# A change to a kernel

A Trainium2 kernel in Tile. Each change is traced through the code before it is run; then its result is given, and at the end why.

## The inputs

From the reference program:

~~~python
kernel_name = 'mk_decoder_postln_d2_seqx_r4_9e67c5'
~~~

The reference program's inputs, by name, type and shape:

~~~text
x: float32 [16, 128, 256]
ctx_1024: float32 [16, 128, 256]
fside_BxSxS2_0: float32 [16, 128, 128]
mask_SxS2_ik0: int32 [128, 128]
L0_attn_gate_norm_w: float32 [256]
L0_attn_gate_w: float32 [8, 256]
L0_attn_shared_gate_w: float32 [1024, 256]
L0_attn_shared_down_w: float32 [256, 512]
L0_attn_expert_gate_w: float32 [8, 1024, 256]
L0_attn_expert_down_w: float32 [8, 256, 512]
L0_xattn_Wq: float32 [256, 256]
L0_xattn_bq: float32 [256]
L0_xattn_Wk: float32 [256, 256]
L0_xattn_bk: float32 [256]
L0_xattn_Wv: float32 [256, 256]
L0_xattn_bv: float32 [256]
L0_xattn_Wo: float32 [256, 256]
L0_xattn_bo: float32 [256]
L0_xattn_distance_scaling: float32 []
L0_ffn_kernel: float32 [256, 256]
L0_ffn_bias: float32 [256]
L0_ffn_a: float32 [256, 16]
L0_ffn_b: float32 [16, 256]
L1_attn_norm_w: float32 [256]
L1_attn_in_proj_w: float32 [256, 1288]
L1_attn_conv_w: float32 [768, 4]
L1_attn_conv_b: float32 [768]
L1_attn_dt_bias: float32 [8]
L1_attn_A_log: float32 [8]
L1_attn_D: float32 [8]
L1_attn_ssm_norm_w: float32 [512]
L1_attn_out_proj_w: float32 [512, 256]
L1_attn_scorer_w1: float32 [256, 64]
L1_attn_scorer_w2: float32 [64, 1]
L1_attn_summ_w: float32 [256, 64]
L1_attn_q_w: float32 [256, 64]
L1_attn_k_w: float32 [64, 64]
L1_attn_v_w: float32 [64, 256]
L1_attn_gate_w: float32 [512, 256]
L1_xattn_W_q: float32 [256, 1024]
L1_xattn_W_k: float32 [256, 1024]
L1_xattn_W_v: float32 [256, 1024]
L1_xattn_W_o: float32 [1024, 256]
L1_ffn_gate_w: float32 [8, 256]
L1_ffn_w_gate: float32 [8, 1024, 256]
L1_ffn_w_up: float32 [8, 1024, 256]
L1_ffn_w_down: float32 [8, 256, 1024]
~~~

## The kernel

This version passes the check below. Parts that the changes do not touch are left out, as marked.

~~~python
from contextlib import ExitStack
from types import SimpleNamespace
import concourse.bass as bass
import concourse.tile as tile
from concourse import mybir
from concourse.masks import make_identity
F32 = mybir.dt.float32
F16 = mybir.dt.float16
BF16 = mybir.dt.bfloat16
I32 = mybir.dt.int32
U32 = mybir.dt.uint32
AF = mybir.ActivationFunctionType
ALU = mybir.AluOpType
AX = mybir.AxisListType
PSUM = bass.MemoryType.PSUM
DRAM = bass.MemoryType.DRAM
P = 128
NB = 16
D = 256
KD = D // P
MAGIC = 12582912.0
class Kernel:
    def __init__(self, tc, ins, ctx):
        self.tc, self.nc, self.ins = tc, tc.nc, ins
        nc = self.nc
        self.const = ctx.enter_context(tc.tile_pool(name="const", bufs=1))
# ... lines 27 to 45 left out
        self.iota = self.new(self.const, [P, 64], F32, "iota")
# ... lines 47 to 50 left out
    def new(self, pool, shape, dtype, tag, bufs=None):
        return pool.tile(shape, dtype, name=tag, tag=tag, bufs=bufs)
    def load(self, pool, name, shape, src=None, rearr=None, **kw):
        t = self.new(pool, shape, F32, name)
        src = self.ins[name] if src is None else src
        self.nc.sync.dma_start(t, src.rearrange(rearr, **kw) if rearr else src)
        return t
    def rows(self, pool, name, n):
        t = self.new(pool, [P, n], F32, name)
        self.nc.sync.dma_start(t, self.ins[name].partition_broadcast(P))
        return t
    def rsqrt(self, pool, out, sums, scale, eps, tag):
        n = out.shape[-1]
        t = self.new(pool, [P, n], F32, tag)[: out.shape[0]]
        self.nc.gpsimd.tensor_scalar(t, sums, scale, eps, ALU.mult, ALU.add)
        return self.nc.gpsimd.tensor_tensor(out, t, self.mhalf[: out.shape[0], :n], ALU.pow)
    def layernorm(self, pool, out, r):
        nc = self.nc
        st = self.new(pool, [P, 6], F32, "ln_st")
        nc.vector.bn_stats(st, r)
        mv = self.new(pool, [P, 2], F32, "ln_mv")
        nc.vector.bn_aggr(mv, st)
        rs = self.new(pool, [P, 1], F32, "ln_rs")
        self.rsqrt(pool, rs, mv[:, 1:2], 1.0, 1e-5, "ln_t")
        nc.vector.tensor_scalar(out, r, mv[:, 0:1], rs, ALU.subtract, ALU.mult)
    def transposed(self, ps, dst, tiles, tag, scale=None):
        nc = self.nc
        for k in range(dst.shape[1]):
            pt = self.new(ps, [P, 512], F32, tag)
            for i, t in enumerate(tiles):
                nc.tensor.transpose(pt[:, i * P:(i + 1) * P], t[:, k * P:(k + 1) * P], self.ident)
            n = len(tiles) * P
            if scale is not None:
                nc.vector.tensor_scalar(dst[:, k, :], pt[:, :n], scale[:, k:k + 1], None, ALU.mult)
            else:
                nc.scalar.copy(dst[:, k, :], pt[:, :n])
NE = 8
CAP = 320
FF = 512
PAIR = 2 * CAP
NT = NE * CAP // P
QW = D // 2 + 4
def stage0(K, ahead):
    tc, nc = K.tc, K.nc
    x = K.x
    with ExitStack() as ctx:
        wp = ctx.enter_context(tc.tile_pool(name="s0_w", bufs=2))
        keep = ctx.enter_context(tc.tile_pool(name="s0_keep", bufs=1))
        work = ctx.enter_context(tc.tile_pool(name="s0_work", bufs=2))
        small = ctx.enter_context(tc.tile_pool(name="s0_small", bufs=4))
        dram = ctx.enter_context(tc.tile_pool(name="s0_dram", bufs=1, space=DRAM))
        ps = ctx.enter_context(tc.tile_pool(name="s0_ps", bufs=2, space=PSUM))
        for b in range(NB):
            nc.sync.dma_start(x[b], K.ins["x"][b])
        xT = [K.new(work, [P, 5, FF], F32, "m_h")[:, :4, :].rearrange("p (k j) n -> p k (j n)", k=KD) for _ in range(2)]
        for i in range(2):
            nc.sync.dma_start(
                xT[i], K.ins["xT"].rearrange("(k p) n -> p k n", p=P)[:, :, i * NB // 2 * P:(i + 1) * NB // 2 * P],
            )
        magic = K.new(keep, [P, 1], F32, "magic")
        nc.vector.memset(magic, MAGIC)
        parts = K.new(keep, [P, 2], F32, "parts")
        nc.vector.memset(parts[:, 0:1], 1.0 / (D * 2 * FF))
        nc.vector.memset(parts[:, 1:2], 1.0 / (D * FF))
        def weights(e):
            w = K.new(wp, [P, 3, 4 * D], F32, "w", bufs=3)
            nc.sync.dma_start(w[:, :2, :], K.ins["w_gate"][e].rearrange("(k p) n -> p k n", p=P))
            nc.sync.dma_start(
                w[:, 2, :].rearrange("p (k n) -> p k n", n=D), K.ins["w_down"][e].rearrange("(k p) n -> p k n", p=P),
            )
            wf = w.rearrange("p k n -> p (k n)")
            gate, down = slice(0, 2 * 4 * D), slice(2 * 4 * D, 3 * 4 * D)
            acc = K.new(small, [P, 2], F32, "w_acc")
            q = K.new(wp, [P, 3, 4 * D], BF16, "q", bufs=6)
            qf = q.rearrange("p k n -> p (k n)")
            nc.scalar.activation(qf[:, gate], wf[:, gate], AF.Abs, accum_out=acc[:, 0:1])
            nc.vector.tensor_reduce(acc[:, 1:2], wf[:, down], AX.X, ALU.add, apply_absolute_value=True)
            tot = K.new(ps, [P, 2], F32, "ps_o")
            nc.tensor.matmul(tot, K.ones, acc, start=True, stop=True)
            mean = K.new(small, [P, 2], F32, "w_mean")
            nc.vector.tensor_tensor(mean, tot, parts, ALU.mult)
            nc.vector.tensor_scalar(mean, mean, 1e-5, None, ALU.max)
            s = K.new(small, [P, 2], F32, "w_s")
            nc.vector.reciprocal(s, mean)
            back = K.new(small, [P, 2], F32, "w_back", bufs=10)
            nc.vector.tensor_scalar(back, mean, 1.0 / 127.0, None, ALU.mult)
            nc.scalar.activation(wf[:, gate], wf[:, gate], AF.Identity, scale=s[:, 0:1], bias=magic)
            nc.scalar.activation(wf[:, down], wf[:, down], AF.Identity, scale=s[:, 1:2], bias=magic)
            nc.vector.tensor_scalar(qf, wf, MAGIC, 1.0, ALU.subtract, ALU.min)
            nc.vector.tensor_scalar(qf, qf, -1.0, None, ALU.max)
            return q, q[:, 2, :].rearrange("p (k n) -> p k n", n=D), back
        ss = K.new(keep, [P, NB], F32, "ss")
        am = K.new(keep, [P, NB], F32, "am")
        for b in range(NB):
            junk = K.new(work, [P, FF], F32, "m_sg", bufs=3)[:, :D]
            nc.scalar.activation(junk, x[b], AF.Square, accum_out=ss[:, b:b + 1])
            nc.vector.tensor_reduce(am[:, b:b + 1], x[b], AX.X, ALU.max, apply_absolute_value=True)
        shared = weights(NE)
        rs_bit = K.new(keep, [P, NB], F32, "rs_bit")
        K.rsqrt(small, rs_bit, ss, 1.0 / D, 1e-8, "rs_t")
        rs_gate = K.new(keep, [P, NB], F32, "rs_gate")
        K.rsqrt(small, rs_gate, ss, 1.0 / D, 1e-6, "rs_t")
        a = K.new(keep, [P, NB], F32, "a")
        nc.vector.tensor_tensor(a, am, rs_bit, ALU.mult)
# ... lines 155 to 160 left out
        for b in range(NB):
            t = K.new(work, [P, FF], F32, "m_sg", bufs=3)[:, :D]
            nc.vector.tensor_scalar(t, x[b], rs_bit[:, b:b + 1], sc[:, b:b + 1], ALU.mult, ALU.mult)
            nc.vector.tensor_scalar(xq[:, b, :D // 2].bitcast(BF16), t, MAGIC, MAGIC, ALU.add, ALU.subtract)
        nc.vector.tensor_copy(xq[:, :, D // 2:D // 2 + 1].bitcast(F32), a.unsqueeze(2))
        gw = K.load(keep, "gate_wT", [P, KD, NE], rearr="(k p) e -> p k e", p=P)
        gn = K.load(keep, "gate_norm_w", [P, KD], rearr="(k p) -> p k", p=P)
        for k in range(KD):
            nc.vector.tensor_scalar(gw[:, k, :], gw[:, k, :], gn[:, k:k + 1], None, ALU.mult)
        lg_ps = K.new(ps, [P, NB, NE], F32, "ps_o")
        for b in range(NB):
            i = b % (NB // 2)
            for k in range(KD):
# ... lines 174 to 176 left out
                )
        W3 = [P, NB, NE]
        def over(v):
            return v.unsqueeze(2).to_broadcast(W3)
# ... lines 181 to 183 left out
        order = K.new(keep, [P, NE], F32, "order")
        nc.gpsimd.iota(
            order, pattern=[[-1, NE]], base=NE, channel_multiplier=0, allow_small_or_imprecise_dtypes=True,
        )
        is_k = []
        left = pr
        for k in range(2):
# ... lines 191 to 196 left out
            nc.vector.tensor_tensor(t, t, over(best), ALU.is_equal)
            is_k.append(t)
            if k == 0:
                left = K.new(keep, W3, F32, "left")
# ... lines 201 to 203 left out
        nc.vector.scalar_tensor_tensor(sel, pr, 0.0, sel, ALU.is_gt, ALU.mult)
        first = K.new(keep, [P, NE, NB], F32, "first")
        nc.vector.memset(first, 1.0)
        nc.vector.memset(first[:, :, 0:1], 0.0)
        sel_e = sel.rearrange("p b e -> p e b")
        sofar = K.new(keep, [P, NE, NB], F32, "sofar")
        nc.vector.tensor_copy(sofar, sel_e)
        run = K.new(keep, [P, NE, NB], F32, "run")
        nc.vector.tensor_tensor_scan(
            run.rearrange("p e b -> p (e b)"), first.rearrange("p e b -> p (e b)"),
            sofar.rearrange("p e b -> p (e b)"), 0.0, ALU.mult, ALU.add,
        )
        nc.vector.tensor_tensor(run, run, sofar, ALU.subtract)
        cum = K.new(ps, [P, NE, NB], F32, "ps_o")
        nc.tensor.matmul(cum, K.upper, sofar, start=True, stop=False)
        nc.tensor.matmul(cum, K.ones, run, start=False, stop=True)
        pos = K.new(keep, W3, F32, "pos")
        nc.vector.tensor_copy(pos, cum.rearrange("p e b -> p b e"))
        kept = K.new(keep, W3, F32, "kept")
        nc.vector.tensor_scalar(kept, pos, float(CAP), None, ALU.is_le)
        nc.vector.tensor_tensor(kept, kept, sel, ALU.mult)
        wk = K.new(keep, W3, F32, "wk")
        nc.vector.tensor_tensor(wk, pr, kept, ALU.mult)
        at = K.new(keep, [P, NE], F32, "at")
        jump = K.new(keep, [P, NE], F32, "jump")
        for e in range(NE):
            nc.vector.memset(at[:, e:e + 1], float(PAIR * (e // 2) + 2 * P * (e % 2) - 1))
            nc.vector.memset(jump[:, e:e + 1], float(64 if e % 2 else 2 * P))
        row = K.new(keep, W3, F32, "row")
        nc.vector.tensor_scalar(row, pos, 2.0 * P, None, ALU.is_gt)
        nc.vector.tensor_tensor(row, row, jump.unsqueeze(1).to_broadcast(W3), ALU.mult)
        nc.vector.tensor_tensor(row, row, pos, ALU.add)
        nc.vector.tensor_tensor(row, row, at.unsqueeze(1).to_broadcast(W3), ALU.add)
        nc.vector.tensor_tensor(row, row, kept, ALU.mult)
        y_dram = K.new(dram, [NE * CAP, D], F32, "y_dram")
        xq_dram = K.new(dram, [NB * P, QW], I32, "xq_dram")
        nc.sync.dma_start(xq_dram.rearrange("(b p) c -> p b c", p=P), xq)
        place = K.new(keep, [P, P], BF16, "place")
        nc.gpsimd.iota(
            place, pattern=[[1, P]], base=0, channel_multiplier=0, allow_small_or_imprecise_dtypes=True,
        )
        number = K.new(keep, [P, 2, NB], BF16, "number")
        nc.gpsimd.iota(
            number[:, 0, :], pattern=[[0, NB]], base=0, channel_multiplier=1, allow_small_or_imprecise_dtypes=True,
        )
        nc.gpsimd.iota(
            number[:, 1, :], pattern=[[P, NB]], base=0, channel_multiplier=0, allow_small_or_imprecise_dtypes=True,
        )
        who = K.new(ps, [P, 2, NT], F32, "ps_o")
        idx, wt = [], []
        for k in range(2):
            t = K.new(small, W3, F32, "pick", bufs=2)
            nc.vector.tensor_tensor(t, is_k[k], row, ALU.mult)
            f = K.new(small, [P, NB], F32, "idx_f")
            nc.vector.tensor_reduce(f, t, AX.X, ALU.add)
            i = K.new(keep, [P, NB], U32, f"idx{k}")
            nc.vector.tensor_copy(i, f)
            t = K.new(small, W3, F32, "pick", bufs=2)
            nc.vector.tensor_tensor(t, is_k[k], wk, ALU.mult)
            w = K.new(keep, [P, NB], F32, f"wt{k}")
            nc.vector.tensor_reduce(w, t, AX.X, ALU.add)
            idx.append(i)
            wt.append(w)
            lost = K.new(small, [P, NB], F32, "lost")
            nc.vector.tensor_scalar(lost, w, 0.0, float(NT * P), ALU.is_equal, ALU.mult)
            nc.vector.tensor_tensor(lost, lost, f, ALU.add)
            i = K.new(small, [P, NB], I32, "row_i")
            nc.vector.tensor_copy(i, lost)
            j = K.new(small, [P, 2, NB], I32, "row_j")
            nc.vector.tensor_scalar(j[:, 0, :], i, P - 1, None, ALU.bitwise_and)
            nc.vector.tensor_scalar(j[:, 1, :], i, 7, None, ALU.logical_shift_right)
            jb = K.new(small, [P, 2, NB], BF16, "row_b")
# ... lines 276 to 280 left out
            )
            in_tile = K.new(work, [P, NB, NT], BF16, "in_tile", bufs=1)
            nc.vector.tensor_tensor(
                in_tile, place[:, :NT].unsqueeze(1).to_broadcast([P, NB, NT]),
                jb[:, 1, :].unsqueeze(2).to_broadcast([P, NB, NT]), ALU.is_equal,
            )
            named = K.new(work, [P, NB, 2, NT], BF16, "named", bufs=1)
            for i in range(2):
                nc.vector.tensor_tensor(
                    named[:, :, i, :], in_tile, number[:, i, :].unsqueeze(2).to_broadcast([P, NB, NT]), ALU.mult,
                )
            for b in range(NB):
                nc.tensor.matmul(
                    who, at_place[:, b, :], named[:, b, :, :],
                    start=(k == 0 and b == 0), stop=(k == 1 and b == NB - 1),
                )
        whose = K.new(keep, [P, NT], F32, "whose")
        nc.vector.tensor_copy(whose, who[:, 0, :])
        nc.vector.tensor_tensor(whose, whose, who[:, 1, :], ALU.add)
        token = K.new(keep, [P, NT], U32, "token")
        nc.vector.tensor_copy(token, whose)
        def first(tiles, rows, factor, bg, bd):
            T = len(tiles)
            xqT = K.new(work, [P, 10, P], BF16, "xqT")
            for t0 in range(0, T, 4):
                n = min(4, T - t0)
                pt = K.new(ps, [P, 8, P], BF16, "ps_t")
                for t in range(n):
                    for k in range(KD):
                        nc.tensor.transpose(pt[:, 2 * t + k, :], rows(t0 + t)[:, k * P:(k + 1) * P], K.identb)
                nc.scalar.copy(xqT[:, 2 * t0:2 * (t0 + n), :], pt[:, :2 * n, :])
            s1 = K.new(small, [P, T], F32, "m_s1")
            nc.vector.tensor_tensor(s1, factor, bg, ALU.mult)
            h = K.new(work, [P, 5, FF], F32, "m_h")
            ss = K.new(small, [P, 5], F32, "m_ss")
            am = K.new(small, [P, 5], F32, "m_am")
            for t in range(T):
                pg = K.new(ps, [P, FF], F32, "ps_g")
                py = K.new(ps, [P, FF], F32, "ps_y")
                for j, dst in enumerate((pg, py)):
                    for part, w in tiles[t]:
                        for k in range(KD):
                            nc.tensor.matmul(
                                dst[part, :], xqT[:, 2 * t + k, part], w[0][:, k, FF * j:FF * j + FF],
                                start=(k == 0), stop=(k == KD - 1),
                            )
                sg = K.new(work, [P, FF], F32, "m_sg", bufs=3)
                nc.scalar.activation(sg, pg, AF.Silu, scale=s1[:, t:t + 1])
                nc.vector.scalar_tensor_tensor(h[:, t, :], py, s1[:, t:t + 1], sg, ALU.mult, ALU.mult)
                nc.scalar.activation(sg, h[:, t, :], AF.Square, accum_out=ss[:, t:t + 1])
                nc.vector.tensor_reduce(am[:, t:t + 1], h[:, t, :], AX.X, ALU.max, apply_absolute_value=True)
            rs = K.new(small, [P, 5], F32, "m_rs")
            last = K.rsqrt(small, rs[:, :T], ss[:, :T], 1.0 / FF, 1e-8, "m_rt")
            a2 = K.new(small, [P, 5], F32, "m_a2")
            nc.vector.tensor_tensor(a2[:, :T], am[:, :T], rs[:, :T], ALU.mult)
            nc.vector.tensor_scalar(a2[:, :T], a2[:, :T], 1e-5, None, ALU.max)
            s2 = K.new(small, [P, 5], F32, "m_s2")
            nc.vector.reciprocal(s2[:, :T], a2[:, :T])
            nc.vector.scalar_tensor_tensor(s2[:, :T], rs[:, :T], 127.0, s2[:, :T], ALU.mult, ALU.mult)
            s3 = K.new(small, [P, 5], F32, "m_s3")
            nc.vector.tensor_tensor(s3[:, :T], a2[:, :T], bd, ALU.mult)
            return tiles, h, s2, s3, last
        def second(state, done):
            tiles, h, s2, s3, _ = state
            for t in range(len(tiles)):
                if t % 2:
                    nc.scalar.activation(h[:, t, :], h[:, t, :], AF.Identity, scale=s2[:, t:t + 1], bias=magic)
                else:
                    nc.vector.tensor_scalar(h[:, t, :], h[:, t, :], s2[:, t:t + 1], MAGIC, ALU.mult, ALU.add)
                pt = K.new(ps, [P, 4, P], F32, "ps_t")
                for k in range(4):
                    nc.tensor.transpose(pt[:, k, :], h[:, t, k * P:(k + 1) * P], K.ident)
                hT = K.new(work, [P, 4, P], BF16, "m_hT", bufs=3)
                if t % 2:
                    nc.vector.tensor_scalar(hT, pt, MAGIC, None, ALU.subtract)
                else:
                    nc.scalar.activation(hT, pt, AF.Identity, bias=unmagic)
                po = K.new(ps, [P, D], F32, "ps_o")
                for part, w in tiles[t]:
                    for k in range(4):
                        nc.tensor.matmul(po[part, :], hT[:, k, part], w[1][:, k, :], start=(k == 0), stop=(k == 3))
                done(t, po, s3[:, t:t + 1])
        unmagic = K.new(keep, [P, 1], F32, "unmagic")
        nc.vector.memset(unmagic, -MAGIC)
        every = slice(0, P)
        def shared4(g):
            return first(
                [[(every, shared)]] * 4, lambda t: xq[:, 4 * g + t, :D // 2].bitcast(BF16), a[:, 4 * g:4 * g + 4],
                shared[2][:, 0:1].to_broadcast([P, 4]), shared[2][:, 1:2].to_broadcast([P, 4]),
            )
        def add4(g, state):
            def add(t, po, s):
                b = 4 * g + t
                nc.vector.scalar_tensor_tensor(x[b], po, s, x[b], ALU.mult, ALU.add)
            second(state, add)
        def fetch(j, after):
            xe = K.new(work, [P, 5, QW], I32, "xe", bufs=2)
            with tc.issue_after(after.ins):
                for t in range(5):
                    nc.gpsimd.indirect_dma_start(
                        out=xe[:, t, :], out_offset=None, in_=xq_dram[:],
                        in_offset=bass.IndirectOffsetOnAxis(ap=token[:, 5 * j + t:5 * j + t + 1], axis=0),
                    )
            return xe
        def routed2(xe, w0, w1):
            backs = []
            for i in range(2):
                t = K.new(small, [P, 5], F32, f"m_b{i}")
                nc.vector.tensor_copy(t[:, 0:2], w0[2][:, i:i + 1].to_broadcast([P, 2]))
                nc.vector.tensor_copy(t[:, 2:4], w1[2][:, i:i + 1].to_broadcast([P, 2]))
                nc.vector.tensor_copy(t[:64, 4:5], w0[2][:64, i:i + 1])
                nc.vector.tensor_copy(t[64:, 4:5], w1[2][64:, i:i + 1])
                backs.append(t)
            return first(
                [[(every, w0)]] * 2 + [[(every, w1)]] * 2 + [[(slice(0, 64), w0), (slice(64, P), w1)]],
                lambda t: xe[:, t, :D // 2].bitcast(BF16),
                xe[:, :, D // 2:D // 2 + 1].bitcast(F32).rearrange("p t c -> p (t c)"), *backs,
            )
        def put2(j, state):
            y = K.new(work, [P, 5, D], F32, "y", bufs=2)
            def put(t, po, s):
                if t % 2:
                    nc.vector.tensor_scalar(y[:, t, :], po, s, None, ALU.mult)
                else:
                    nc.scalar.mul(y[:, t, :], po, s)
            second(state, put)
            nc.sync.dma_start(y_dram[PAIR * j:PAIR * j + PAIR, :].rearrange("(t p) c -> p t c", p=P), y)
        ws, xe = {}, {}
        before = None
        for i in range(4 + NE // 2):
            if i < 4:
                state = shared4(i)
            else:
                j = i - 4
                state = routed2(xe.pop(j), ws[2 * j], ws[2 * j + 1])
            if i < 4:
                ws[i] = weights(i)
            if i == 1:
                ahead()
            if i == 3:
                ws[4] = weights(4)
            if 2 <= i < 6:
                xe[i - 2] = fetch(i - 2, state[4])
            if i > 0:
                (add4 if i <= 4 else put2)(*before)
            if i == 4:
                ws[5] = weights(5)
            elif i == 5:
                ws[6], ws[7] = weights(6), weights(7)
            before = (i, state) if i < 4 else (i - 4, state)
        put2(*before)
        after = None
        for b0 in range(0, NB, 4):
            st = K.new(small, [P, 4, 6], F32, "ln_st4")
            mv = K.new(small, [P, 4, 2], F32, "ln_mv4")
            for i in range(4):
                b = b0 + i
                if i % 2 == 0:
                    g = K.new(work, [P, 5, D], F32, "y", bufs=2)
                for k in range(2):
                    gk = g[:, 2 * (i % 2) + k, :]
                    with tc.issue_after(after.ins) if after is not None and i >= 2 else ExitStack():
                        nc.gpsimd.indirect_dma_start(
                            out=gk, out_offset=None, in_=y_dram[:],
                            in_offset=bass.IndirectOffsetOnAxis(ap=idx[k][:, b:b + 1], axis=0),
                        )
                    nc.vector.scalar_tensor_tensor(x[b], gk, wt[k][:, b:b + 1], x[b], ALU.mult, ALU.add)
                nc.vector.bn_stats(st[:, i, :], x[b])
                nc.vector.bn_aggr(mv[:, i, :], st[:, i, :])
            rs = K.new(small, [P, 4], F32, "ln_rs4")
            after = K.rsqrt(small, rs, mv[:, :, 1:2].rearrange("p b c -> p (b c)"), 1.0, 1e-5, "ln_t4")
            for i in range(4):
                b = b0 + i
                nc.vector.tensor_scalar(x[b], x[b], mv[:, i, 0:1], rs[:, i:i + 1], ALU.subtract, ALU.mult)
def softmax8(K, small, pr):
    nc = K.nc
    m = K.new(small, [P, NB], F32, "sm_m")
    nc.vector.tensor_reduce(m, pr, AX.X, ALU.max)
    nc.vector.tensor_tensor(pr, pr, m.unsqueeze(2).to_broadcast([P, NB, NE]), ALU.subtract)
    nc.scalar.activation(pr, pr, AF.Exp)
    s = K.new(small, [P, NB], F32, "sm_s")
    nc.vector.tensor_reduce(s, pr, AX.X, ALU.add)
    nc.vector.reciprocal(s, s)
    nc.vector.tensor_tensor(pr, pr, s.unsqueeze(2).to_broadcast([P, NB, NE]), ALU.mult)
NH = 16
HD = 16
# ... lines 467 to 469 left out
        K.load(pool, n, [P, KD, D], rearr="(k p) n -> p k n", p=P)
# ... lines 471 to 473 left out
        K.load(pool, n, [P, KD], rearr="(k p) -> p k", p=P) for n in ("l0x_bq", "l0x_bk", "l0x_bv")
# ... lines 475 to 479 left out
def stage1(K, w, ctxT):
    tc, nc = K.tc, K.nc
    x = K.x
    with ExitStack() as ctx:
        keep = ctx.enter_context(tc.tile_pool(name="s1_keep", bufs=1))
        grp = ctx.enter_context(tc.tile_pool(name="s1_grp", bufs=2))
        work = ctx.enter_context(tc.tile_pool(name="s1_work", bufs=2))
        small = ctx.enter_context(tc.tile_pool(name="s1_small", bufs=4))
        ps = ctx.enter_context(tc.tile_pool(name="s1_ps", bufs=2, space=PSUM))
# ... lines 489 to 498 left out
        pi = K.new(keep, [P, 1], I32, "pi")
        nc.gpsimd.iota(pi, pattern=[[0, 1]], base=0, channel_multiplier=1)
        nc.vector.tensor_scalar(pi, pi, 4, 1, ALU.logical_shift_right, ALU.bitwise_and)
        mine = K.new(keep, [P, 2], F32, "mine")
        nc.vector.tensor_copy(mine[:, 1:2], pi)
# ... lines 504 to 524 left out
        def turn(g):
            xT[g] = K.new(grp, [P, KD, 512], F32, "xT")
            K.transposed(ps, xT[g], x[4 * g:4 * g + 4], "ps_m")
        def queries(g):
            qT[g] = K.new(grp, [P, KD, 512], F32, "qT")
            for c in range(KD):
                pq = K.new(ps, [P, 512], F32, "ps_m")
                for k in range(KD):
                    nc.tensor.matmul(pq, w.q[:, k, c * P:(c + 1) * P], xT[g][:, k, :], start=(k == 0), stop=(k == 1))
                nc.scalar.activation(qT[g][:, c, :], pq, AF.Identity, scale=HD ** -0.5, bias=bq[:, c:c + 1])
        def keys(g, c):
            if c == 0:
                kT[g] = K.new(grp, [P, KD, 2, 512], F32, "kT")
            pk = K.new(ps, [P, 512], F32, "ps_m")
            for k in range(KD):
                nc.tensor.matmul(
                    pk, w.k[:, k, c * P:(c + 1) * P], ctxT[:, k, g * 512:g * 512 + 512], start=(k == 0), stop=(k == 1),
                )
            for j in range(2):
                nc.scalar.activation(
                    kT[g][:, c, j, :], pk, AF.Identity, scale=mine[:, j:j + 1], bias=bk[:, c, j:j + 1],
                )
        def values(b):
            pv = K.new(ps, [P, NH // 2, 2, HD], F32, "ps_m")
            for k in range(KD):
                nc.tensor.matmul(pv, ctxT[:, k, b * P:(b + 1) * P], w.v[:, k, :], start=(k == 0), stop=(k == 1))
            for j in range(2):
                nc.vector.tensor_copy(
                    vals[b % 3].rearrange("p (h i) j d -> p h i j d", i=2)[:, :, j, j, :], pv[:, :, j, :],
                )
        def weights(b):
            g, i = divmod(b, 4)
            at = slice(i * P, i * P + P)
            s[b] = K.new(work, [P, 4, 2, 2, P], F32, "s", bufs=3)
            pss = [K.new(ps, [P, 2, 2, 2, P], F32, "ps_s") for _ in range(2)]
            for c in range(KD):
                for r in range(4):
                    rows = slice(32 * r, 32 * r + 32)
                    nc.tensor.matmul(
                        pss[r // 2][:, r % 2, c, :, :], qT[g][rows, c, at], kT[g][rows, c, :, at],
                        start=True, stop=True,
                    )
            for h in range(2):
                half = s[b][:, 2 * h:2 * h + 2, :, :, :].rearrange("p r c j k -> p (r c j) k")
                nc.vector.tensor_tensor(
                    half, pss[h].rearrange("p r c j k -> p (r c j) k"),
                    bias[:, b, :].unsqueeze(1).to_broadcast([P, 8, P]), ALU.add,
                )
                m = K.new(small, [P, 8], F32, "m")
                nc.vector.tensor_reduce(m, half, AX.X, ALU.max, negate=True)
                for i in range(8):
                    nc.scalar.activation(half[:, i, :], half[:, i, :], AF.Exp, bias=m[:, i:i + 1])
        def turn_weights(b):
            for r in range(4):
                sr = s[b][:, r, :, :, :].rearrange("p c j k -> p (c j) k")
                pt = K.new(ps, [P, 4, P], F32, "ps_t", bufs=1)
                for i in range(4):
                    nc.tensor.transpose(pt[:, i, :], sr[:, i, :], K.ident)
                if r % 2:
                    nc.vector.tensor_copy(sr, pt)
                else:
                    nc.scalar.copy(sr, pt)
# ... lines 587 to 607 left out
        def finish(b):
            py = K.new(ps, [P, D], F32, "ps_m")
            for k in range(KD):
                nc.tensor.matmul(py, oT[b][:, k, :], w.o[:, k, :], start=(k == 0), stop=(k == 1))
            r = K.new(work, [P, D], F32, "r")
            nc.gpsimd.tensor_tensor(r, x[b], bo, ALU.add)
            nc.vector.tensor_tensor(r, r, py, ALU.add)
            K.layernorm(small, x[b], r)
# ... lines 616 to 641 left out
def load2(K, pool):
    w = SimpleNamespace()
    w.kernel = K.load(pool, "l0f_kernel", [P, KD, D], rearr="(k p) n -> p k n", p=P)
    w.aT = K.load(pool, "l0f_aT", [16, D])
    w.b = K.load(pool, "l0f_b", [16, D])
    w.bias = K.rows(pool, "l0f_bias", D)
    return w
def stage2(K, wts):
    tc, nc = K.tc, K.nc
    x = K.x
    with ExitStack() as ctx:
        work = ctx.enter_context(tc.tile_pool(name="s2_work", bufs=3))
        small = ctx.enter_context(tc.tile_pool(name="s2_small", bufs=4))
        ps = ctx.enter_context(tc.tile_pool(name="s2_ps", bufs=2, space=PSUM))
# ... lines 656 to 686 left out
SH = 8
SP = 64
DI = SH * SP
NST = 128
CONV = DI + 2 * NST
CG = CONV // P
TAPS = 4
SLOTS = 50
SUM = 64
# ... lines 696 to 712 left out
def stage3(K, w, between):
    tc, nc = K.tc, K.nc
    with ExitStack() as ctx:
        keep = ctx.enter_context(tc.tile_pool(name="s3_keep", bufs=1, side="right"))
# ... lines 717 to 734 left out
def ssm(K, w, m):
    tc, nc = K.tc, K.nc
    x = K.x
    with ExitStack() as ctx:
        grp = ctx.enter_context(tc.tile_pool(name="s3_grp", bufs=2))
        work = ctx.enter_context(tc.tile_pool(name="s3_work", bufs=2))
        small = ctx.enter_context(tc.tile_pool(name="s3_small", bufs=2))
        ps = ctx.enter_context(tc.tile_pool(name="s3_ps", bufs=2, space=PSUM))
        ctx.enter_context(tc.manual_schedule(engines={mybir.EngineType.PE}))
        xnT, cT, st = {}, {}, {n: SimpleNamespace() for n in range(NB)}
# ... lines 745 to 778 left out
        W = [P, NB, SH]
# ... lines 780 to 816 left out
        def mine(n):
            return slice(n % 4 * P, n % 4 * P + P)
# ... lines 819 to 847 left out
        def gate(n):
            pz = K.new(ps, [P, DI], F32, "ps_m", bufs=3)
            for k in range(KD):
                nc.tensor.matmul(
                    pz, xnT[n // 4][:, k, mine(n)], w.inp[:, k, :DI], start=(k == 0), stop=(k == KD - 1),
                )
            st[n].sz = K.new(work, [P, DI], F32, "sz")
            nc.scalar.activation(st[n].sz, pz, AF.Tanh)
            nc.vector.scalar_tensor_tensor(st[n].sz, st[n].sz, 1.0, pz, ALU.add, ALU.mult)
        def outer(n):
            s = st[n]
            py = K.new(ps, [P, SH, SP], F32, "ps_y")
            for h in range(SH):
                nc.tensor.matmul(py[:, h, :], s.mT[:, h, :], s.xd[:, h, :], start=True, stop=True)
            nc.vector.tensor_tensor(s.yr, s.yr, py, ALU.add)
            s.yf = s.yr.rearrange("p h d -> p (h d)")
            nc.gpsimd.tensor_tensor(s.yf, s.yf, s.sz, ALU.mult)
            ys = K.new(small, [P, 1], F32, "ys")
            nc.scalar.activation(s.sz, s.yf, AF.Square, accum_out=ys)
            s.yrs = K.new(small, [P, 1], F32, "yrs")
            K.rsqrt(small, s.yrs, ys, 1.0 / DI, 1e-5, "yrs_t")
        def turned(n):
            pt = K.new(ps, [P, 512], F32, "ps_m", bufs=3)
            for k in range(DI // P):
                nc.tensor.transpose(pt[:, k * P:(k + 1) * P], st[n].yf[:, k * P:(k + 1) * P], K.ident)
            st[n].yrT = K.new(work, [P, DI // P, P], F32, "yrT")
            nc.scalar.copy(st[n].yrT.rearrange("p k t -> p (k t)"), pt)
        def projected(n):
            po = K.new(ps, [P, D], F32, "ps_y")
            for k in range(DI // P):
                nc.tensor.matmul(po, st[n].yrT[:, k, :], w.out[:, k, :], start=(k == 0), stop=(k == DI // P - 1))
            st[n].y = K.new(work, [P, D], F32, "y")
            nc.scalar.mul(st[n].y, po, st[n].yrs)
            nc.vector.scalar_tensor_tensor(x[n], x[n], 2.0, st[n].y, ALU.mult, ALU.add)
        def kept(n):
            pt = K.new(ps, [P, KD, P], F32, "ps_y")
            for k in range(KD):
                nc.tensor.transpose(pt[:, k, :], st[n].y[:, k * P:(k + 1) * P], K.ident)
            nc.scalar.copy(m.yT[:, :, n * P:(n + 1) * P], pt)
# ... lines 887 to 908 left out
        def ranked(g):
            mine = slice(4 * g, 4 * g + 4)
            W = [P, 4, P]
# ... lines 912 to 979 left out
def memory(K, w, m, kv):
    tc, nc = K.tc, K.nc
    x = K.x
    with ExitStack() as ctx:
        one = ctx.enter_context(tc.tile_pool(name="s3m_one", bufs=1, side="right"))
        work = ctx.enter_context(tc.tile_pool(name="s3m_work", bufs=2, side="right"))
        small = ctx.enter_context(tc.tile_pool(name="s3m_small", bufs=4, side="right"))
        ps = ctx.enter_context(tc.tile_pool(name="s3m_ps", bufs=2, space=PSUM))
        ctx.enter_context(tc.manual_schedule(engines={mybir.EngineType.PE}))
        parts = kv.parts(kv.ahead)
        def meanwhile(n):
            for _ in range(n):
                next(parts, None)
# ... lines 993 to 998 left out
        nc.tensor.matmul(ptot, K.ones, sums, start=True, stop=True)
# ... lines 1000 to 1003 left out
        some = K.new(small, [P, 1], F32, "some")
        nc.vector.tensor_scalar(some, count, 0.0, 0.5, ALU.is_gt, ALU.mult)
        nc.vector.tensor_tensor(cond, cond, some, ALU.mult)
        iota = K.iota[:, :SLOTS]
# ... lines 1008 to 1014 left out
        W = [P, NB // 2, SLOTS]
# ... lines 1016 to 1037 left out
        H = [P, 8, SLOTS]
# ... lines 1039 to 1084 left out
HK = 64
NC = NH * HK // P
def load4(K, pool):
    w = SimpleNamespace()
    w.k, w.v = (
        K.load(pool, n, [P, KD, NH * HK], rearr="(k p) n -> p k n", p=P) for n in ("l1x_W_k", "l1x_W_v")
    )
    w.mask = K.new(pool, [P, P], I32, "mask")
    K.nc.sync.dma_start(w.mask, K.ins["mask"])
    return w
def load4_rest(K, w, pool):
    w.q, w.o = [], []
    for k in range(KD):
        t = K.new(pool, [P, 4, 2 * P], F32, "half", bufs=4).rearrange("p c n -> p (c n)")
        K.nc.sync.dma_start(t, K.ins["l1x_W_q"][k * P:(k + 1) * P, :])
        w.q.append(t)
    for i in range(2):
        t = K.new(pool, [P, 4, 2 * P], F32, "half", bufs=4)
        K.nc.sync.dma_start(t, K.ins["l1x_W_o"].rearrange("(k p) n -> p k n", p=P)[:, 4 * i:4 * i + 4, :])
        w.o.append(t)
class Context4:
    G = 2
    ahead = 3
    def __init__(self, K, w, ctxT, ring, ps):
        self.K, self.w, self.ctxT, self.ring, self.ps = K, w, ctxT, ring, ps
        self.kT, self.v = {}, {}
    def project(self, dst, wt, src, scale):
        K, nc = self.K, self.K.nc
        for c in range(0, NC, 2):
# ... lines 1114 to 1124 left out
    def keys(self, g):
        n = self.G * P
        self.kT[g] = [self.K.new(self.ring, [P, 4, 2 * P], F32, "ring") for _ in range(2)]
        yield from self.project(self.kT[g], [self.w.k[:, k, :] for k in range(KD)], self.ctxT[:, :, g * n:g * n + n], 1.0)
    def values(self, b):
        K, nc = self.K, self.K.nc
# ... lines 1131 to 1141 left out
    def parts(self, pairs):
        for g in range(pairs):
            yield from self.keys(g)
            for i in range(self.G):
                yield from self.values(self.G * g + i)
def all_of(parts):
    for _ in parts:
        pass
def stage4(K, w, kv):
    tc, nc = K.tc, K.nc
    x = K.x
    with ExitStack() as ctx:
        keep = ctx.enter_context(tc.tile_pool(name="s4_keep", bufs=1))
        grp = ctx.enter_context(tc.tile_pool(name="s4_grp", bufs=2))
        work = ctx.enter_context(tc.tile_pool(name="s4_work", bufs=2))
        small = ctx.enter_context(tc.tile_pool(name="s4_small", bufs=4))
        ps = ctx.enter_context(tc.tile_pool(name="s4_ps", bufs=2, space=PSUM))
# ... lines 1159 to 1161 left out
        G = kv.G
# ... lines 1163 to 1165 left out
        def turn(g):
            xT[g] = K.new(grp, [P, KD, n], F32, "xT", bufs=1)
            pt = K.new(kv.ps, [P, KD, n], F32, "ps_m")
            for k in range(KD):
                for i in range(G):
                    nc.tensor.transpose(pt[:, k, i * P:(i + 1) * P], x[G * g + i][:, k * P:(k + 1) * P], K.ident)
            nc.scalar.copy(xT[g], pt)
        def queries(g):
            qT[g] = [K.new(grp, [P, 4, 2 * P], F32, f"qT{j}") for j in range(2)]
            all_of(kv.project(qT[g], w.q, xT[g], HK ** -0.5))
        def weights(b):
            g, at = divmod(b, G)
            mine = slice(at * P, at * P + P)
            s[b] = K.new(work, [P, NH, P], F32, "s")
            for j in range(2):
                half = s[b][:, 8 * j:8 * j + 8, :]
                pss = K.new(ps, [P, 2, 4, P], F32, "ps_s")
                for c in range(4):
                    for r in range(2):
                        rows = slice(64 * r, 64 * r + 64)
                        nc.tensor.matmul(
                            pss[:, r, c, :], qT[g][j][rows, c, mine], kT[g][j][rows, c, mine],
                            start=True, stop=True,
                        )
                nc.vector.tensor_tensor(
                    half, pss.rearrange("p r c k -> p (r c) k"), hide.unsqueeze(1).to_broadcast([P, 8, P]), ALU.add,
                )
                m = K.new(small, [P, 8], F32, "m")
                nc.vector.tensor_reduce(m, half, AX.X, ALU.max, negate=True)
                t = K.new(small, [P, 8], F32, "t")
                for i in range(8):
                    nc.scalar.activation(
                        half[:, i, :], half[:, i, :], AF.Exp, bias=m[:, i:i + 1], accum_out=t[:, i:i + 1],
                    )
                nc.vector.reciprocal(t, t)
                nc.gpsimd.tensor_tensor(half, half, t.unsqueeze(2).to_broadcast([P, 8, P]), ALU.mult)
        def turn_weights(b):
            for i in range(4):
                pt = K.new(ps, [P, 4, P], F32, "ps_t")
                for j in range(4):
                    nc.tensor.transpose(pt[:, j, :], s[b][:, 4 * i + j, :], K.ident)
                if i % 2:
                    nc.vector.tensor_copy(s[b][:, 4 * i:4 * i + 4, :], pt)
                else:
                    nc.scalar.copy(s[b][:, 4 * i:4 * i + 4, :], pt)
        def attend4(b):
            oT[b] = K.new(work, [P, NC, P], F32, "oT")
            for j in range(2):
                po = K.new(ps, [P, 4, P], F32, "ps_t")
                for c in range(4):
                    for r in range(2):
                        nc.tensor.matmul(
                            po[64 * r:64 * r + 64, c, :], v[b][:, 2 * (4 * j + c) + r, :], s[b][:, 8 * j + 4 * r + c, :],
                            start=True, stop=True,
                        )
                nc.scalar.copy(oT[b][:, 4 * j:4 * j + 4, :], po)
        def finish(b):
            py = K.new(kv.ps, [P, D], F32, "ps_m")
            for c in range(NC):
                nc.tensor.matmul(py, oT[b][:, c, :], w.o[c // 4][:, c % 4, :], start=(c == 0), stop=(c == NC - 1))
            r = K.new(work, [P, D], F32, "r", bufs=1)
            nc.vector.tensor_tensor(r, x[b], py, ALU.add)
            K.layernorm(small, x[b], r)
        last = NB // G
# ... lines 1230 to 1255 left out
TOK = 32
FI = 1024
def load5(K, pool, e):
    w = SimpleNamespace()
    w.gate, w.up, w.down = (
        K.load(pool, n, [P, nk, m], src=K.ins[n][e], rearr="(k p) n -> p k n", p=P)
        for n, nk, m in (("l1f_gateT", KD, FI), ("l1f_upT", KD, FI), ("l1f_downT", FI // P, D))
    )
    return w
def stage5(K, wp, ready, out, ring):
    tc, nc = K.tc, K.nc
    x = K.x
    with ExitStack() as ctx:
        keep = ctx.enter_context(tc.tile_pool(name="s5_keep", bufs=1))
        work = ctx.enter_context(tc.tile_pool(name="s5_work", bufs=2))
        small = ctx.enter_context(tc.tile_pool(name="s5_small", bufs=4))
        ps = ctx.enter_context(tc.tile_pool(name="s5_ps", bufs=2, space=PSUM))
# ... lines 1273 to 1300 left out
        W = [P, 4, NE, TOK]
# ... lines 1302 to 1369 left out
def decoder(tc, ins, out):
    with ExitStack() as ctx:
        K = Kernel(tc, ins, ctx)
        def pool(stack, name, **kw):
            return stack.enter_context(tc.tile_pool(name=name, **{"bufs": 1, **kw}))
        with ExitStack() as until4:
            shared = pool(until4, "w_ctx", side="right")
            w = SimpleNamespace()
            with ExitStack() as until2:
                p12 = pool(until2, "w_12")
                def ahead():
                    w.ctxT = K.load(shared, "ctxT", [P, KD, NB * P], rearr="(k p) n -> p k n", p=P)
                    w.one, w.two = load1(K, p12), load2(K, p12)
# ... lines 1383 to 1389 left out
            def between():
                ring = pool(ctx, "ring", bufs=12)
                load4_rest(K, w.four, ring)
                ps = pool(until4, "kv_ps", bufs=2, space=PSUM)
                w.kv = Context4(K, w.four, w.ctxT, ring, ps)
                return w.kv
# ... lines 1396 to 1403 left out
    def T(a):
        return np.ascontiguousarray(np.swapaxes(a, -1, -2))
# ... lines 1406 to 1439 left out
def kernel(**inputs):
# ... lines 1441 to 1444 left out
    ins = {
        n[len("in_"):-len("_dram")]: nc.dram_tensor(n, v.shape, mybir.dt.from_np(v.dtype), kind="ExternalInput").ap()
        for n, v in arrays.items()
    }
    out = nc.dram_tensor("out_0_dram", (NB, P, D), F32, kind="ExternalOutput").ap()
# ... lines 1450 to 1454 left out
~~~

## The check

Each version is built for the chip and then run in the instruction-level simulator with its race detector on. The run must end, and the outputs must be finite and agree with the reference within bounds. A version can fail by a data race, a semaphore race, a deadlock, NaN or inf, wrong values, a read of memory that it has not written, or a refusal by the build. The simulator fills memory that was never written with NaN and refuses most reads of bytes that still belong to an earlier tile. Tile gives a tile its slot at its first write; tiles of one tag take their slots in the order in which the code first writes them, while other ready work may be reordered; a deadlock over slots is found when the kernel is built. The race detector takes semaphore waits and drains, with what follows from them, as order. Queue order serves between TensorE's matmuls and transposes, except in the row-tile case below; on another engine it does not order a compute instruction's write after an earlier compute instruction's read, whatever the distance. It also counts as data races, when nothing orders them, two engines on one PSUM bank and 32-partition quadrant, reads included; two matmuls from different row tiles of one tiling mode into one bank and quadrant; and two Pool instructions in which different Q7 cores both read or both write the same 16 partitions, the cores being counted from each operand's start partition. A wait on an engine's compute instruction covers its earlier compute instructions. Most reads of SBUF or PSUM bytes last written under another tensor's name are refused, padding included.

## Change 1, to the kernel above

~~~diff
--- before.py
+++ after.py
@@ -235,34 +235,32 @@
         nc.vector.tensor_tensor(row, row, pos, ALU.add)
         nc.vector.tensor_tensor(row, row, at.unsqueeze(1).to_broadcast(W3), ALU.add)
         nc.vector.tensor_tensor(row, row, kept, ALU.mult)
-        y_dram = K.new(dram, [NE * CAP, D], F32, "y_dram")
         xq_dram = K.new(dram, [NB * P, QW], I32, "xq_dram")
         nc.sync.dma_start(xq_dram.rearrange("(b p) c -> p b c", p=P), xq)
         place = K.new(keep, [P, P], BF16, "place")
         nc.gpsimd.iota(
             place, pattern=[[1, P]], base=0, channel_multiplier=0, allow_small_or_imprecise_dtypes=True,
         )
-        number = K.new(keep, [P, 2, NB], BF16, "number")
+        number = K.new(keep, [P, 3, NB], BF16, "number")
         nc.gpsimd.iota(
             number[:, 0, :], pattern=[[0, NB]], base=0, channel_multiplier=1, allow_small_or_imprecise_dtypes=True,
         )
-        nc.gpsimd.iota(
-            number[:, 1, :], pattern=[[P, NB]], base=0, channel_multiplier=0, allow_small_or_imprecise_dtypes=True,
-        )
+        for k in range(2):
+            nc.gpsimd.iota(
+                number[:, 1 + k, :], pattern=[[P, NB]], base=P + k * NB * P, channel_multiplier=0,
+                allow_small_or_imprecise_dtypes=True,
+            )
         who = K.new(ps, [P, 2, NT], F32, "ps_o")
-        idx, wt = [], []
+        wt = []
         for k in range(2):
             t = K.new(small, W3, F32, "pick", bufs=2)
             nc.vector.tensor_tensor(t, is_k[k], row, ALU.mult)
             f = K.new(small, [P, NB], F32, "idx_f")
             nc.vector.tensor_reduce(f, t, AX.X, ALU.add)
-            i = K.new(keep, [P, NB], U32, f"idx{k}")
-            nc.vector.tensor_copy(i, f)
             t = K.new(small, W3, F32, "pick", bufs=2)
             nc.vector.tensor_tensor(t, is_k[k], wk, ALU.mult)
             w = K.new(keep, [P, NB], F32, f"wt{k}")
             nc.vector.tensor_reduce(w, t, AX.X, ALU.add)
-            idx.append(i)
             wt.append(w)
             lost = K.new(small, [P, NB], F32, "lost")
             nc.vector.tensor_scalar(lost, w, 0.0, float(NT * P), ALU.is_equal, ALU.mult)
@@ -287,7 +285,7 @@
             named = K.new(work, [P, NB, 2, NT], BF16, "named", bufs=1)
             for i in range(2):
                 nc.vector.tensor_tensor(
-                    named[:, :, i, :], in_tile, number[:, i, :].unsqueeze(2).to_broadcast([P, NB, NT]), ALU.mult,
+                    named[:, :, i, :], in_tile, number[:, i * (1 + k), :].unsqueeze(2).to_broadcast([P, NB, NT]), ALU.mult,
                 )
             for b in range(NB):
                 nc.tensor.matmul(
@@ -297,8 +295,12 @@
         whose = K.new(keep, [P, NT], F32, "whose")
         nc.vector.tensor_copy(whose, who[:, 0, :])
         nc.vector.tensor_tensor(whose, whose, who[:, 1, :], ALU.add)
+        goes = K.new(keep, [P, NT], U32, "goes")
+        nc.vector.tensor_copy(goes, whose)
+        nc.vector.tensor_scalar(whose, whose, float(NB * P - P), None, ALU.add)
         token = K.new(keep, [P, NT], U32, "token")
         nc.vector.tensor_copy(token, whose)
+        nc.vector.tensor_scalar(token, token, NB * P - 1, None, ALU.bitwise_and)
         def first(tiles, rows, factor, bg, bd):
             T = len(tiles)
             xqT = K.new(work, [P, 10, P], BF16, "xqT")
@@ -397,61 +399,80 @@
                 xe[:, :, D // 2:D // 2 + 1].bitcast(F32).rearrange("p t c -> p (t c)"), *backs,
             )
         def put2(j, state):
-            y = K.new(work, [P, 5, D], F32, "y", bufs=2)
             def put(t, po, s):
+                y = K.new(work, [P, D], F32, "y1", bufs=4)
                 if t % 2:
-                    nc.vector.tensor_scalar(y[:, t, :], po, s, None, ALU.mult)
+                    nc.vector.tensor_scalar(y, po, s, None, ALU.mult)
                 else:
-                    nc.scalar.mul(y[:, t, :], po, s)
+                    nc.scalar.mul(y, po, s)
+                nc.gpsimd.indirect_dma_start(
+                    out=y_dram[:], out_offset=bass.IndirectOffsetOnAxis(ap=goes[:, 5 * j + t:5 * j + t + 1], axis=0),
+                    in_=y, in_offset=None,
+                )
             second(state, put)
-            nc.sync.dma_start(y_dram[PAIR * j:PAIR * j + PAIR, :].rearrange("(t p) c -> p t c", p=P), y)
-        ws, xe = {}, {}
-        before = None
-        for i in range(4 + NE // 2):
-            if i < 4:
-                state = shared4(i)
-            else:
-                j = i - 4
-                state = routed2(xe.pop(j), ws[2 * j], ws[2 * j + 1])
-            if i < 4:
-                ws[i] = weights(i)
-            if i == 1:
-                ahead()
-            if i == 3:
-                ws[4] = weights(4)
-            if 2 <= i < 6:
-                xe[i - 2] = fetch(i - 2, state[4])
-            if i > 0:
-                (add4 if i <= 4 else put2)(*before)
-            if i == 4:
-                ws[5] = weights(5)
-            elif i == 5:
-                ws[6], ws[7] = weights(6), weights(7)
-            before = (i, state) if i < 4 else (i - 4, state)
-        put2(*before)
-        after = None
-        for b0 in range(0, NB, 4):
-            st = K.new(small, [P, 4, 6], F32, "ln_st4")
-            mv = K.new(small, [P, 4, 2], F32, "ln_mv4")
+        y_dram = K.new(dram, [P + 2 * NB * P, D], F32, "y_dram")
+        def combine(b0):
+            st = K.new(small, [P, 4, 6], F32, "ln_st4", bufs=2)
+            mv = K.new(small, [P, 4, 2], F32, "ln_mv4", bufs=2)
+            g = K.new(wp, [P, 3, 4 * D], F32, "w", bufs=3).rearrange("p t (j c) -> p (t j) c", c=D)
+            for i in range(0, 4, 2):
+                for k in range(2):
+                    at = P + (k * NB + b0 + i) * P
+                    nc.sync.dma_start(
+                        g[:, 4 * k + i:4 * k + i + 2, :], y_dram[at:at + 2 * P, :].rearrange("(b p) c -> p b c", p=P),
+                    )
             for i in range(4):
                 b = b0 + i
-                if i % 2 == 0:
-                    g = K.new(work, [P, 5, D], F32, "y", bufs=2)
                 for k in range(2):
-                    gk = g[:, 2 * (i % 2) + k, :]
-                    with tc.issue_after(after.ins) if after is not None and i >= 2 else ExitStack():
-                        nc.gpsimd.indirect_dma_start(
-                            out=gk, out_offset=None, in_=y_dram[:],
-                            in_offset=bass.IndirectOffsetOnAxis(ap=idx[k][:, b:b + 1], axis=0),
-                        )
-                    nc.vector.scalar_tensor_tensor(x[b], gk, wt[k][:, b:b + 1], x[b], ALU.mult, ALU.add)
+                    nc.vector.scalar_tensor_tensor(
+                        x[b], g[:, 4 * k + i, :], wt[k][:, b:b + 1], x[b], ALU.mult, ALU.add,
+                    )
                 nc.vector.bn_stats(st[:, i, :], x[b])
                 nc.vector.bn_aggr(mv[:, i, :], st[:, i, :])
-            rs = K.new(small, [P, 4], F32, "ln_rs4")
-            after = K.rsqrt(small, rs, mv[:, :, 1:2].rearrange("p b c -> p (b c)"), 1.0, 1e-5, "ln_t4")
+            rs = K.new(small, [P, 4], F32, "ln_rs4", bufs=2)
+            K.rsqrt(small, rs, mv[:, :, 1:2].rearrange("p b c -> p (b c)"), 1.0, 1e-5, "ln_t4")
             for i in range(4):
                 b = b0 + i
                 nc.vector.tensor_scalar(x[b], x[b], mv[:, i, 0:1], rs[:, i:i + 1], ALU.subtract, ALU.mult)
+        ws, xe = {}, {}
+        last = None
+        for i in range(4 + NE // 2):
+            if 2 <= i < 6:
+                state = routed2(xe.pop(i - 2), ws[2 * i - 4], ws[2 * i - 3])
+                rest = (put2, i - 2, state)
+            else:
+                g = i if i < 2 else i - 4
+                state = shared4(g)
+                rest = (add4, g, state)
+            if i == 0:
+                ws[0], ws[1] = weights(0), weights(1)
+            elif i == 1:
+                ws[2], ws[3] = weights(2), weights(3)
+                none = K.new(work, [P, FF], F32, "m_sg", bufs=3)
+                nc.gpsimd.memset(none, 0.0)
+                nc.sync.dma_start(
+                    y_dram[P:, :].rearrange("(p n) c -> p n c", p=P),
+                    none[:, :D].unsqueeze(1).to_broadcast([P, 2 * NB, D]),
+                )
+            elif i == 2:
+                ws[4] = weights(4)
+            if i == 3:
+                ahead()
+            if 1 <= i < 5:
+                xe[i - 1] = fetch(i - 1, state[4])
+            if i > 0:
+                last[0](*last[1:])
+            if i == 2:
+                ws[5] = weights(5)
+            elif i == 3:
+                ws[6], ws[7] = weights(6), weights(7)
+            elif i == 7:
+                combine(0)
+                combine(4)
+            last = rest
+        last[0](*last[1:])
+        combine(8)
+        combine(12)
 def softmax8(K, small, pr):
     nc = K.nc
     m = K.new(small, [P, NB], F32, "sm_m")
~~~

### Trace

1. The diff, hunk by hunk.
 - Routing hunk: `y_dram` is removed here. `number` grows to `[P, 3, NB]` BF16, with planes 1 and 2 based at `P + k * NB * P`. `idx` and its U32 tiles are dropped.
 - `named` hunk: it picks plane `i * (1 + k)`.
 - `whose` hunk: a new U32 `goes` in `keep`; `token` is made from `whose + 1920`, masked with 2047.
 - `put2` hunk: tag `y` (bufs 2) becomes `y1` `[P, D]` (bufs 4), and each tile is scattered to `y_dram` through `goes`.
 - `combine` hunk: `y_dram` becomes `[P + 2*NB*P, D]`. `combine` loads through tag `w` (bufs 3), and the `ln_*4` tags take bufs 2.
 - Main loop hunk: steps 0 and 1 are shared groups 0 and 1, steps 2 to 5 are routed pairs 0 to 3, and steps 6 and 7 are shared groups 2 and 3. The calls of `weights`, `fetch` and `ahead` move, and a zero fill of `y_dram` is added.

2. Numbers. Plane 1 holds 128 + 128b, from 128 to 2048. Plane 2 holds 2176 + 128b, up to 4096. All are multiples of 128 with a multiplier of at most 32, so BF16 holds them exactly. Plane 0 holds p up to 127, also exact. For k=0 the index is 0 then 1, and for k=1 it is 0 then 2, so every plane read has been written. The widened `number` is fully written by three iotas.

3. Is `goes` in bounds? Its maximum is 127 + 4096 = 4223, and `y_dram` has 128 + 4096 = 4224 rows. An empty slot gives 0, a row in the first 128, which `combine` never reads because its `at` starts at 128. Repeated zeros in one scatter keep one writer's data, as the Trainium skill's DMA page says of duplicate indices; that row is discarded. Real destinations are unique, one for each (k, token). In bounds.

4. Is `token` right? For k=0, p + 128 + 128b + 1920 = 2048 + p + 128b, and the mask gives p + 128b. For k=1 the sum is 4096 + p + 128b, with the same result. An empty slot gives 1920, a valid row of `xq_dram`. The mask is an integer operation on a 32-bit tile on VectorE, of the kind already used for `j`. The values agree.

5. Zero fill. `y_dram[P:, :]` has 4096 rows, equal to 128 × 32, and the source broadcast is `[P, 32, D]`. The memset covers the whole of `none`. It is emitted at i=1, and the first `put2` comes at i=3. Both write overlapping parts of one tracked tile, so the scatter waits. Dropped tokens read 0 with weight 0. Unwritten DRAM is therefore not met in rows 128 and up.

6. Names. `put2` refers to `y_dram`, which is assigned before the main loop calls it. `combine` views `w` as `[P, 12, D]` and uses planes 0 to 7. For k=1, i=2 it writes planes 6 and 7, and it reads 4k+i up to 7. For b0=12, k=1, i=2 the start is 128 + (16+14)·128 = 3968 and the end is 4224, which fits.

7. Space. `y` held 2 × 5 KiB and `y1` holds 4 × 1 KiB, so the work pool shrinks. The other growth is small.

8. Lifetimes of tag `q`: `q = K.new(wp, [P, 3, 4 * D], BF16, "q", bufs=6)`. The allocations in code order are:
 - Before the loop: `shared = weights(NE)`, 1 slot.
 - i=0: `ws[0], ws[1]`, total 3.
 - i=1: `ws[2], ws[3]`, total 5.
 - i=2: `ws[4]`, total 6.
 - i=2, after `last[0](*last[1:])`: `ws[5] = weights(5)`, the seventh.

9. Does any of the six come free before the seventh is written?
 - `shared` is read by `shared4(2)` at i=6, `shared4(3)` at i=7 and their `add4` calls, so it stays live to the end.
 - q0 and q1 are read in `first` at i=2, and `w[1][:, k, :]` is read in `second` from `put2(0, ...)`. At i=2, `last` is `(add4, 1, ...)`; `put2(0)` is called only at i=3.
 - q2 and q3 are read by `routed2(1)` at i=3 and by `put2(1)` at i=4.
 - q4 is read from i=4.
 The earliest release is thus that of q0, after the matmuls of `put2(0)`, which lie behind `weights(5)` in the code.

10. Waiting for later code need not be fatal, since other ready work may move ahead. Can `put2(0)` in fact overtake `weights(5)`? The first write of q5 is `nc.scalar.activation(qf[:, gate], wf[:, gate], AF.Abs, accum_out=acc[:, 0:1])`. It needs the slot, and the same instruction produces `acc[:, 0:1]`. Next come `tot = K.new(ps, [P, 2], F32, "ps_o")` and `nc.tensor.matmul(tot, K.ones, acc, start=True, stop=True)`. That matmul is the first write of `tot` and reads `acc`, so it waits for the Abs.

11. In `put2(0)`, `second` has `po = K.new(ps, [P, D], F32, "ps_o")`, the same tag in the same pool. Tiles of one tag are first written in code order, so the `po` tiles of pair 0 come after the `tot` of expert 5. The circle is:
 - the Abs of expert 5 waits for the release of q0 or q1;
 - that release waits for the down matmuls of `put2(0)` into `po`;
 - `po` waits behind `tot` of expert 5 in tag `ps_o`;
 - `tot` waits for `acc`, written by that Abs.
 Two `ps_o` slots do not help, because what binds is the order of first writes.

12. Did the version before the change have this circle? There `shared` was last read by `add4(3)` at i=4, emitted just before `ws[5] = weights(5)`. Its `po` tiles precede `tot` of expert 5, so q5 took the shared slot. `weights(6), weights(7)` came after `put2(0)`, which freed q0 and q1. The count always closed on earlier code. The reordered loop keeps `shared` alive to i=7 and loses exactly that slot. A similar shortfall would follow for expert 7 at i=3, when only q0 and q1 have come free for experts 5, 6 and 7.

13. Remaining places. In `combine(0)` and `combine(4)` at i=7, tag `w` gets its slots after expert 7, and those are released by the rounding instructions. They come before `add4(3)` and touch only x[0..7], whose groups 0 and 1 were added at i=1 and i=2. These hold no fault of their own. The omitted lines do not touch `q` allocation as far as the printed calls show, and the verdict does not rest on them.

14. Weighing. Indices, bounds, initialisation and DRAM ordering close. The circle over tags `q` and `ps_o` holds on every schedule and is met when slots are assigned at build, before any simulated value exists. The forecast is a deadlock at expert 5's weights.

Verdict before the run: it deadlocks (chance of passing: 4 in 100).

### Result

The version deadlocked.

~~~text
DeadlockException: Deadlock detected!
Tile q_985 (needed by I-986, InstActivation from kernel.py::126) is waiting for a slot of tag 'q' (without tag= or offset=, a tile's tag is its name) of pool 's0_w' (bufs=6); all of that tag's slots are held by q_193, q_565, q_585, q_677, q_697, q_893.
Tile m_hT_1208 (needed by I-1209, InstTensorScalarPtr from kernel.py::357) is waiting for a slot of tag 'm_hT' (without tag= or offset=, a tile's tag is its name) of pool 's0_work' (bufs=3); all of that tag's slots are held by m_hT_1154, m_hT_1172, m_hT_1190.
Tile ps_t_1293 (needed by I-1294, InstMatmult from kernel.py::312) is waiting for a slot of tag 'ps_t' (without tag= or offset=, a tile's tag is its name) of pool 's0_ps' (bufs=2); all of that tag's slots are held by ps_t_1203, ps_t_1221.
If the tiles on a line above must be live at the same time, raise bufs= for their tag or give some of them another tag.
  line 1471, in kernel: with tile.TileContext(nc) as tc:
~~~

## Trying a fix

Steps 9 to 11 found it: q_985 is expert 5's Abs output (I-986), and q_193 to q_893 are shared and experts 0 to 4. Calling `weights(5)` after `put2(0)`, and experts 6 and 7 after `put2(1)`, supplies released slots without the space a seventh buffer costs.

~~~diff
--- before.py
+++ after.py
@@ -463,7 +463,7 @@
             if i > 0:
                 last[0](*last[1:])
-            if i == 2:
+            if i == 3:
                 ws[5] = weights(5)
-            elif i == 3:
+            elif i == 4:
                 ws[6], ws[7] = weights(6), weights(7)
             elif i == 7:
~~~

At i=3 `put2(0)` frees two q slots before expert 5 takes one; at i=4 `put2(1)` frees two more, so experts 6 and 7 find three. Each still precedes its `routed2`, at i=4 and i=5. No buffer grows. The remaining risk is a hidden second fault: the scatters' repeated row 0, the masking of the U32 `token`, or the zero fill. Those look sound on paper but have not yet been simulated. Chance of passing: 79 in 100.

The patched version passed the check.

The run confirms that the later calls let the build order every instruction, and the check passes; nothing was run on a chip. The patch cures the fault for the check, with no buffer added. Experts 5, 6 and 7 are now prepared one step later than in change 1, which leaves one step instead of two before their `routed2`. The scatter, zero fill and `token` mask passed with it, though no run tested them alone.

## Why change 1 failed

What decides is Tile's slot rule as the check states it: tiles of one tag are first written in code order, so a release that lies behind a later `ps_o` tile cannot supply the `q` slot which the earlier `ps_o` tile depends on. Before the change, `add4(3)` at i=4 ended the use of `shared` just ahead of `weights(5)`; change 1 moved that call behind the loop.

On a chip. The build stops while the instructions are being ordered, so no program exists and nothing reaches a chip.

The trace in hindsight. Steps 8 to 11 decided it. One detail in step 1 is false, without bearing on the verdict: `ln_st4`, `ln_mv4` and `ln_rs4` take `bufs=2`, but `ln_t4`, made inside `K.rsqrt`, keeps the pool's 4. The result settles the `q` count; the `ps_o` link fits the held `m_hT` tiles but is not printed. The second shortfall in step 12 is arithmetic and was not run by itself. The patched version does not have it, since experts 6 and 7 wait until after `put2(1)`. The scatter, zero fill and `combine` of steps 2 to 6 stand unchanged in it.

To carry over. When a loop is reordered, recount each ring tag at every allocation, including a long-lived tile such as `shared`. Then check that the release needed lies in code before the allocation, or at least does not depend on anything that waits for that allocation, such as a later tile of a tag whose earlier tile needs it.
